# A change to a kernel

A Trainium2 kernel in Tile for eight cores. Each change is traced through the code before it is run; then its result is given, and at the end why.

## The inputs

From the reference program:

~~~python
kernel_name = 'mk_seq_postln_d2_jaxref_r8_a78cc7'
~~~

The reference program's inputs, by name, type and shape, before any split over the cores:

~~~text
L0_attn_x: bfloat16 [32, 256, 128]
L0_attn_Wqkv: bfloat16 [384, 128]
L0_attn_Wo: bfloat16 [128, 128]
L0_ffn_Wr: bfloat16 [128, 8]
L0_ffn_W1: bfloat16 [8, 128, 512]
L0_ffn_W2: bfloat16 [8, 512, 128]
L1_attn_Wq: bfloat16 [128, 1024]
L1_attn_Wk: bfloat16 [128, 256]
L1_attn_Wv: bfloat16 [128, 256]
L1_attn_Wo: bfloat16 [1024, 128]
L1_ffn_g1: bfloat16 [128]
L1_ffn_Wq: bfloat16 [128, 128]
L1_ffn_Wdkv: bfloat16 [128, 64]
L1_ffn_Wuk: bfloat16 [64, 128]
L1_ffn_Wuv: bfloat16 [64, 128]
L1_ffn_Wo: bfloat16 [128, 128]
L1_ffn_g2: bfloat16 [128]
L1_ffn_gate_w: bfloat16 [128, 8]
L1_ffn_w1: bfloat16 [8, 128, 256]
L1_ffn_w2: bfloat16 [8, 256, 128]
~~~

## The kernel

This version passes the check below.

~~~python
from contextlib import ExitStack
import ml_dtypes
import numpy as np
import concourse.bass as bass
import concourse.tile as tile
from concourse import mybir
F32 = mybir.dt.float32
BF = mybir.dt.bfloat16
AF = mybir.ActivationFunctionType
OP = mybir.AluOpType
AX = mybir.AxisListType
BIG = float(2.0**60)
SCALE8 = 1.0 / 8**0.5
def input_shard_spec():
    return {}
def _constants():
    p = np.arange(128)
    c = {}
    c["ident"] = np.eye(128)
    slot = np.arange(32)
    s_hl, s_dup, s_b2, s_h = slot // 16, (slot // 8) % 2, (slot // 4) % 2, slot % 4
    col_h = p // 32
    e2 = np.zeros((128, 2, 128))
    ind = np.zeros((128, 2, 32))
    for b2 in range(2):
        e = ((s_dup == 0) & (s_b2 == b2))[:, None] & (s_h[:, None] == col_h[None, :])
        e2[:, b2, :] = np.tile(e, (4, 1))
        ind[:, b2, :] = (col_h[:, None] == s_h[None, :]) & (s_b2 == b2)[None, :]
    c["e2"] = e2.reshape(128, 256)
    c["ind"] = ind.reshape(128, 64)
    r = p % 32
    c["rs"] = (r[:, None] == (p % 32)[None, :]).astype(float)
    k = np.arange(32)
    c["um1"] = np.where(k[None, :] > r[:, None], BIG, 0.0)
    c["um2"] = np.where(r[:, None] > k[None, :], BIG, 0.0)
    c["vmask"] = (col_h[:, None] == ((p // 8) % 4)[None, :]).astype(float)
    c["tri"] = (p[:, None] <= p[None, :]).astype(float)
    c["umq"] = np.where(p[None, :] > p[:, None], -BIG, 0.0)
    c["umk"] = np.where(p[:, None] > p[None, :], -BIG, 0.0)
    f = {}
    f["ident"] = np.eye(128)
    f["delta"] = (r[:, None] == k[None, :]).astype(float)
    f["cmask"] = (((p // 8) % 4)[:, None] == np.arange(4)[None, :]).astype(float)
    f["hmask"] = (col_h[:, None] == np.arange(4)[None, :]).astype(float)
    f["csel"] = np.where(r >= 16, -1.0, 0.0)[:, None]
    return c, f
PATTERNS = [
    [(0, 0, 0), (0, 1, 256), (0, 7, 480)],
    [(0, 2, 0), (0, 6, 192), (0, 3, 256), (0, 5, 416)],
    [(1, 0, 0), (1, 1, 256), (1, 7, 480)],
    [(1, 2, 0), (1, 6, 192), (1, 3, 256), (1, 5, 416)],
    [(0, 4, 0), (1, 4, 128)],
]
PWIDTH = [512, 512, 512, 512, 256]
POOL_SQUARES = (0, 2)
def kernel(tc, ins, outs):
    nc = tc.nc
    out = outs[0]
    dbg = list(outs[1:])
    V, S, G, T = nc.vector, nc.scalar, nc.gpsimd, nc.tensor
    def bc(ap, axis, n):
        a = ap.unsqueeze(axis)
        sh = list(a.shape)
        sh[axis] = n
        return a.to_broadcast(sh)
    def dump(k, h, ap):
        if len(dbg) > k:
            nc.sync.dma_start(out=dbg[k][:, 4 * h : 4 * h + 4, :], in_=ap)
    cb, cf = _constants()
    cbn, cfn = list(cb), list(cf)
    cb_np = np.concatenate([cb[n] for n in cbn], axis=1).astype(ml_dtypes.bfloat16)
    cf_np = np.concatenate([cf[n] for n in cfn], axis=1).astype(np.float32)
    cb_d = nc.inline_tensor(cb_np, name="cst_b")
    cf_d = nc.inline_tensor(cf_np, name="cst_f")
    low_np = np.zeros((8, 8), np.float32)
    for i in range(8):
        low_np[i, :i] = 1.0
    low_d = nc.inline_tensor(low_np, name="cst_low")
    pid = nc.sync.partition_id()
    with ExitStack() as es:
        es.enter_context(nc.allow_low_precision("bf16 operands"))
        es.enter_context(nc.allow_non_contiguous_dma("small loads"))
        cp = es.enter_context(tc.sbuf_pool(name="const", bufs=1))
        wp = es.enter_context(tc.sbuf_pool(name="work", bufs=1))
        rp = es.enter_context(tc.sbuf_pool(name="round", bufs=2))
        sp = es.enter_context(tc.sbuf_pool(name="small", bufs=2))
        ps = es.enter_context(tc.psum_pool(name="ps", bufs=4))
        S.preload_act_table_set("natural_log_exp_and_others")
        cbt = cp.tile([128, cb_np.shape[1]], BF, name="cbt")
        cft = cp.tile([128, cf_np.shape[1]], F32, name="cft")
        x_tm = [cp.tile([128, 4, 128], BF, name=f"x_tm{h}") for h in range(2)]
        wqkv_tm = cp.tile([128, 3, 128], BF, name="wqkv_tm")
        wo0_tm = cp.tile([128, 128], BF, name="wo0_tm")
        nc.scalar.dma_start(out=wqkv_tm[:], in_=ins["L0_attn_Wqkv"][:, :].rearrange("(c p) d -> p c d", p=128))
        nc.scalar.dma_start(out=cbt[:], in_=cb_d[:, :])
        nc.scalar.dma_start(out=cft[:], in_=cf_d[:, :])
        for h in range(2):
            nc.sync.dma_start(
                out=x_tm[h][:],
                in_=ins["L0_attn_x"][bass.ds(pid * 2 + 16 * h, 2), :, :].rearrange("b (h p) d -> p (b h) d", p=128),
            )
        nc.sync.dma_start(out=wo0_tm[:], in_=ins["L0_attn_Wo"][:, :])
        C, Fc = {}, {}
        o = 0
        for n in cbn:
            w = cb[n].shape[1]
            C[n] = cbt[:, o : o + w]
            o += w
        o = 0
        for n in cfn:
            w = cf[n].shape[1]
            Fc[n] = cft[:, o : o + w]
            o += w
        ones_b = cp.tile([128, 128], BF, name="ones_b")
        V.memset(ones_b[:], 1.0)
        def load(name, shape, src):
            t = cp.tile(shape, BF, name=name)
            nc.sync.dma_start(out=t[:], in_=src)
            return t
        wr = load("wr", [128, 8], ins["L0_ffn_Wr"][:, :])
        w1 = load("w1", [128, 8, 512], ins["L0_ffn_W1"][:, :, :].rearrange("e d f -> d e f"))
        w2 = load("w2", [128, 8, 4, 128], ins["L0_ffn_W2"][:, :, :].rearrange("e (f p) d -> p e f d", p=128))
        wq1 = load("wq1", [128, 1024], ins["L1_attn_Wq"][:, :])
        wk1 = load("wk1", [128, 256], ins["L1_attn_Wk"][:, :])
        wv1 = load("wv1", [128, 256], ins["L1_attn_Wv"][:, :])
        wo1 = load("wo1", [128, 8, 128], ins["L1_attn_Wo"][:, :].rearrange("(c p) d -> p c d", p=128))
        wqm = load("wqm", [128, 128], ins["L1_ffn_Wq"][:, :])
        wom = load("wom", [128, 128], ins["L1_ffn_Wo"][:, :])
        gw = load("gw", [128, 8], ins["L1_ffn_gate_w"][:, :])
        wdkv = cp.tile([128, 128], BF, name="wdkv")
        wuk = cp.tile([128, 128], BF, name="wuk")
        wuv = cp.tile([128, 128], BF, name="wuv")
        for r in range(2):
            nc.sync.dma_start(out=wdkv[:, 64 * r : 64 * r + 64], in_=ins["L1_ffn_Wdkv"][:, :])
            nc.sync.dma_start(out=wuk[64 * r : 64 * r + 64, :], in_=ins["L1_ffn_Wuk"][:, :])
            nc.sync.dma_start(out=wuv[64 * r : 64 * r + 64, :], in_=ins["L1_ffn_Wuv"][:, :])
        gg = cp.tile([128, 2], BF, name="gg")
        nc.sync.dma_start(out=gg[:, 0:1], in_=ins["L1_ffn_g1"][:].rearrange("(p o) -> p o", o=1))
        nc.sync.dma_start(out=gg[:, 1:2], in_=ins["L1_ffn_g2"][:].rearrange("(p o) -> p o", o=1))
        mw1 = load("mw1", [128, 8, 256], ins["L1_ffn_w1"][:, :, :].rearrange("e d f -> d e f"))
        mw2 = load("mw2", [128, 8, 2, 128], ins["L1_ffn_w2"][:, :, :].rearrange("e (f p) d -> p e f d", p=128))
        lowt = cp.tile([128, 8], F32, name="lowt")
        nc.sync.dma_start(out=lowt[:], in_=low_d[bass.ds(pid, 1), :].to_broadcast([128, 8]))
        ggf = cp.tile([128, 2], F32, name="ggf")
        G.tensor_copy(ggf[:], gg[:])
        wT = cp.tile([128, 4, 128], BF, name="wT")
        pt = ps.tile([128, 1024], BF, name="psb", tag="s0")
        for i in range(3):
            T.transpose(pt[:, i * 128 : (i + 1) * 128], wqkv_tm[:, i, :], C["ident"])
        V.tensor_copy(wT[:, 0:3].rearrange("p a b -> p (a b)"), pt[:, 0:384])
        pt = ps.tile([128, 1024], BF, name="psb", tag="s1")
        T.transpose(pt[:, 0:128], wo0_tm[:], C["ident"])
        V.tensor_copy(wT[:, 3, :], pt[:, 0:128])
        wkd = cp.tile([128, 4, 2, 64], BF, name="wkd")
        G.tensor_copy(wkd[:], bc(wk1[:].rearrange("p (n d) -> p n d", d=64), 2, 2))
        cnt_every = [None, None]
        def half(h):
            def wt(shape, dt, name, tag=None):
                return wp.tile(shape, dt, name=f"{name}{h}", tag=f"{tag or name}{h}")
            def st(shape, dt, name):
                return sp.tile(shape, dt, name=f"{name}{h}", tag=f"{name}{h}", bufs=1)
            def bank():
                return ps.tile([128, 512], F32, name=f"pss{h}", tag=f"s{h}")
            def bank_bf():
                return ps.tile([128, 1024], BF, name=f"psb{h}", tag=f"s{h}")
            bankn = bank
            def attn8(q_fn, k_fn, v_lhs, v_rhs, softmax):
                QT = wt([128, 512], BF, "QT")
                KT = wt([128, 512], BF, "KT")
                pq, pk = bankn(), bankn()
                q_fn(pq[:])
                k_fn(pk[:])
                V.tensor_scalar(QT[:], pq[:], -SCALE8, None, OP.mult)
                S.copy(KT[:], pk[:])
                QKx = wt([128, 2, 2, 8, 4, 32], BF, "QKx", "A8")
                Qx, Kx = QKx[:, 0], QKx[:, 1]
                exps = [(QT, Qx), (KT, Kx)]
                if softmax:
                    QTl = wt([128, 512], BF, "QTl", "xb16")
                    V.scalar_tensor_tensor(QTl[:], pq[:], -SCALE8, QT[:], OP.mult, OP.subtract)
                    KTl = wt([128, 512], BF, "KTl", "xT")
                    V.tensor_tensor(KTl[:], pk[:], KT[:], OP.subtract)
                    Kxl = wt([128, 2, 8, 4, 32], BF, "Kxl", "C8")
                    exps.append((KTl, Kxl[:]))
                for src, dst in exps:
                    for hh in range(4):
                        V.tensor_scalar(
                            dst.rearrange("p b j h k -> p (b j) h k")[:, :, hh, :],
                            src[:].rearrange("p (a k) -> p a k", k=32),
                            Fc["cmask"][:, hh : hh + 1],
                            None,
                            OP.mult,
                        )
                mst = wt([128, 8, 4, 2], F32, "mst")
                for j in range(8):
                    wd = 32 * (j + 1)
                    for gp in range(2):
                        p2 = [bankn(), bankn()]
                        for b in range(2):
                            for i in range(2):
                                g = 2 * gp + i
                                rows = slice(32 * g, 32 * g + 32)
                                T.matmul(p2[i][:, b * wd : (b + 1) * wd], lhsT=Qx[rows, b, j].rearrange("p h k -> p (h k)"), rhs=KT[rows, b * 256 : b * 256 + wd], start=b == 0, stop=False)
                            for i in range(2):
                                g = 2 * gp + i
                                rows = slice(32 * g, 32 * g + 32)
                                T.matmul(p2[i][:, (b + 1) * wd - 32 : (b + 1) * wd], lhsT=C["rs"][rows, :], rhs=C["um1"][rows, :], start=False, stop=b == 1)
                        for i in range(2):
                            V.tensor_reduce(mst[:, j, 2 * gp + i, :], p2[i][:, 0 : 2 * wd].rearrange("p (b k) -> p b k", b=2), AX.X, OP.min)
                yield
                lam, lamS = [None], [None]
                def split():
                    hi = st([128, 256], BF, "hi")
                    V.tensor_copy(hi[:], lam[0][:])
                    ls = sp.tile([128, 256], BF, name=f"ls{h}", tag=f"ls{h}", bufs=2)
                    V.scalar_tensor_tensor(ls[:], hi[:], Fc["csel"], lam[0][:], OP.mult, OP.add)
                    lamS[0] = ls
                mm = st([128, 64, 4], F32, "mm")
                V.tensor_tensor(mm[:], bc(mst[:].rearrange("p j g b -> p (j g b)"), 2, 4), bc(Fc["hmask"], 1, 64), OP.mult)
                mx = wt([128, 8, 4, 4, 8], F32, "mx", "A4")
                mmv = mm[:].rearrange("p (a b) h -> p a (b h)", b=2)
                G.tensor_copy(mx[:].rearrange("p j g r c -> p (j g) r c"), bc(mmv, 2, 4))
                p = bank()
                for j in range(8):
                    T.matmul(p[:, j * 32 : (j + 1) * 32], lhsT=mx[:, j].rearrange("p g r c -> p (g r c)"), rhs=Fc["delta"], start=True, stop=True)
                lam[0] = sp.tile([128, 256], F32, name=f"lam{h}", tag=f"lam{h}")
                V.tensor_scalar(lam[0][:], p[:, 0:256], -1.0, 0.0 if softmax else 1.0, OP.mult, OP.add)
                split()
                Vx = wt([128, 16, 128], BF, "Vx")
                v4 = wt([v_lhs.shape[0], 16, 4, 32], BF, "v4", "A4")
                G.tensor_copy(v4[:], bc(v_lhs[:].rearrange("p (a k) -> p a k", k=32), 2, 4))
                for q in range(4):
                    p = bank()
                    for i in range(4):
                        bj = q * 4 + i
                        T.matmul(p[:, i * 128 : (i + 1) * 128], lhsT=v4[:, bj].rearrange("p a b -> p (a b)"), rhs=v_rhs, start=True, stop=True)
                    V.tensor_tensor(Vx[:, q * 4 : (q + 1) * 4, :], p[:].rearrange("p (a c) -> p a c", c=128), bc(C["vmask"], 1, 4), OP.mult)
                yield
                def weights(consume):
                    for pi, pat in enumerate(PATTERNS):
                        W = PWIDTH[pi]
                        n = len(pat)
                        w = rp.tile([128, 4, 512], BF, name=f"w{h}", tag=f"w{h}", bufs=2)
                        if not softmax:
                            L = rp.tile([128, 4, 512], F32, name=f"L{h}", tag=f"L{h}", bufs=1)
                        for gp in range(2):
                            p2 = [bankn(), bankn()]
                            for it, (b, j, off) in enumerate(pat):
                                wd = 256 - 32 * j
                                qs = slice(b * 256 + 32 * j, b * 256 + 256)
                                for i in range(2):
                                    rows = slice(64 * gp + 32 * i, 64 * gp + 32 * i + 32)
                                    ob = p2[i][:, off : off + wd]
                                    kx = Kx[rows, b, j].rearrange("p h k -> p (h k)")
                                    T.matmul(ob, lhsT=kx, rhs=QT[rows, qs], start=it == 0, stop=False)
                                    if softmax:
                                        T.matmul(ob, lhsT=kx, rhs=QTl[rows, qs], start=False, stop=False)
                                if softmax:
                                    for i in range(2):
                                        rows = slice(64 * gp + 32 * i, 64 * gp + 32 * i + 32)
                                        T.matmul(p2[i][:, off : off + wd], lhsT=Kxl[rows, b, j].rearrange("p h k -> p (h k)"), rhs=QT[rows, qs], start=False, stop=False)
                                for i in range(2):
                                    rows = slice(64 * gp + 32 * i, 64 * gp + 32 * i + 32)
                                    T.matmul(p2[i][:, off : off + 32], lhsT=C["rs"][rows, :], rhs=C["um2"][rows, :], start=False, stop=False)
                            for it, (b, j, off) in enumerate(pat):
                                wd = 256 - 32 * j
                                for i in range(2):
                                    rows = slice(64 * gp + 32 * i, 64 * gp + 32 * i + 32)
                                    T.matmul(p2[i][:, off : off + wd], lhsT=C["e2"][rows, b * 128 : (b + 1) * 128], rhs=lamS[0][rows, 32 * j : 256], start=False, stop=it == n - 1)
                            for i in range(2):
                                g = 2 * gp + i
                                if softmax:
                                    S.activation(w[:, g, 0:W], p2[i][:, 0:W], AF.Exp, scale=-1.0)
                                else:
                                    S.activation(L[:, g, 0:W], p2[i][:, 0:W], AF.Ln)
                        if not softmax:
                            S.activation(w[:, :, 0:W], L[:, :, 0:W], AF.Exp, scale=-1.0)
                            V.tensor_scalar(w[:, :, 0:W], w[:, :, 0:W], 1e6, None, OP.min)
                        consume(pi, pat, W, w)
                        yield
                def newton():
                    s = bank()
                    def consume(pi, pat, W, w):
                        w2t = rp.tile([128, 4, 512], BF, name=f"w2t{h}", tag=f"w2t{h}", bufs=1)
                        (G if pi in POOL_SQUARES else V).tensor_tensor(w2t[:, :, 0:W], w[:, :, 0:W], w[:, :, 0:W], OP.mult)
                        for src, base in ((w, 0), (w2t, 256)):
                            for it, (b, j, off) in enumerate(pat):
                                wd = 256 - 32 * j
                                for g in range(4):
                                    T.matmul(
                                        s[32 * g : 32 * g + 32, base + 32 * j : base + 256],
                                        lhsT=C["ind"][:, b * 32 : (b + 1) * 32],
                                        rhs=src[:, g, off : off + wd],
                                        start=pi == 0 and it == 0 and base == 0,
                                        stop=pi == 4 and it == 1 and base == 256,
                                        tile_position=(0, 32 * g),
                                    )
                    yield from weights(consume)
                    rec = st([128, 256], F32, "rec")
                    V.reciprocal(rec[:], s[:, 256:512])
                    u = st([128, 256], F32, "u")
                    V.scalar_tensor_tensor(u[:], s[:, 0:256], 1.0, rec[:], OP.subtract, OP.mult)
                    nl = sp.tile([128, 256], F32, name=f"lam{h}", tag=f"lam{h}")
                    V.tensor_tensor(nl[:], lam[0][:], u[:], OP.add)
                    lam[0] = nl
                    split()
                    yield
                if not softmax:
                    for _ in range(4):
                        yield from newton()
                od, dn = bank(), bank()
                def consume(pi, pat, W, w):
                    for it, (b, j, off) in enumerate(pat):
                        wd = 256 - 32 * j
                        sl = slice(b * 256 + 32 * j, b * 256 + 256)
                        for dst, lhs in ((od, None), (dn, C["vmask"][:, 0:32])):
                            for g in range(4):
                                T.matmul(
                                    dst[32 * g : 32 * g + 32, sl],
                                    lhsT=Vx[:, b * 8 + j, 32 * g : 32 * g + 32] if lhs is None else lhs,
                                    rhs=w[:, g, off : off + wd],
                                    start=pi == 0 and it == 0,
                                    stop=pi == 4 and it == 1,
                                    tile_position=(0, 32 * g),
                                )
                yield from weights(consume)
                ld = wt([128, 512], F32, "ld", "acc")
                S.activation(ld[:], dn[:], AF.Ln)
                S.activation(ld[:], ld[:], AF.Exp, scale=-1.0)
                V.tensor_tensor(ld[:], od[:], ld[:], OP.mult)
                oT = wt([128, 2, 512], BF, "oT")
                V.tensor_copy(oT[:, 0], ld[:])
                V.tensor_tensor(oT[:, 1], ld[:], oT[:, 0], OP.subtract)
                return oT
            def out_proj(oT, w, z, x):
                p = bank()
                for i in range(4):
                    for r in range(2):
                        T.matmul(p[:, i * 128 : (i + 1) * 128], lhsT=oT[:, r, i * 128 : (i + 1) * 128], rhs=w, start=r == 0, stop=r == 1)
                V.tensor_tensor(z[:].rearrange("p a b -> p (a b)"), p[:], x[:].rearrange("p a b -> p (a b)"), OP.add)
            def stats(z):
                s6 = st([128, 4, 6], F32, "s6")
                mv = st([128, 4, 2], F32, "mv")
                for i in range(4):
                    V.bn_stats(s6[:, i, :], z[:, i, :])
                    V.bn_aggr(mv[:, i, :], s6[:, i, :])
                return mv
            def rsqrt(dst, src, eps):
                V.tensor_scalar(dst, src, eps, None, OP.add)
                S.activation(dst, dst, AF.Ln)
                S.activation(dst, dst, AF.Exp, scale=-0.5)
            def layernorm(dst, z):
                mv = stats(z)
                rs = st([128, 4], F32, "rs")
                rsqrt(rs[:], mv[:, :, 1], 1e-5)
                for i in range(4):
                    V.tensor_scalar(dst[:, i, :], z[:, i, :], mv[:, i, 0:1], rs[:, i : i + 1], OP.subtract, OP.mult)
            def rms_norm(dst, z):
                mv = stats(z)
                rs = st([128, 4], F32, "rs")
                V.tensor_tensor(rs[:], mv[:, :, 0], mv[:, :, 0], OP.mult)
                V.tensor_tensor(rs[:], rs[:], mv[:, :, 1], OP.add)
                rsqrt(rs[:], rs[:], 1e-6)
                for i in range(4):
                    V.tensor_scalar(dst[:, i, :], z[:, i, :], rs[:, i : i + 1], None, OP.mult)
            def split_T(src, scale=None):
                p = bank()
                for i in range(4):
                    T.transpose(p[:, i * 128 : (i + 1) * 128], src[:, i, :], Fc["ident"])
                hi = wt([128, 512], BF, "hiT")
                lo = wt([128, 512], BF, "loT")
                if scale is None:
                    S.copy(hi[:], p[:])
                    V.tensor_tensor(lo[:], p[:], hi[:], OP.subtract)
                else:
                    S.activation(hi[:], p[:], AF.Copy, scale=scale)
                    V.scalar_tensor_tensor(lo[:], p[:], scale, hi[:], OP.mult, OP.subtract)
                return hi, lo
            def router(hi, lo, w):
                p = bank()
                for t in range(4):
                    ob = p[:, t * 8 : (t + 1) * 8]
                    T.matmul(ob, lhsT=hi[:, t * 128 : (t + 1) * 128], rhs=w, start=True, stop=False)
                    T.matmul(ob, lhsT=lo[:, t * 128 : (t + 1) * 128], rhs=w, start=False, stop=True)
                pv = p[:, 0:32].rearrange("p (t e) -> p t e", e=8)
                mx = st([128, 4], F32, "lmx")
                V.tensor_reduce(mx[:], pv, AX.X, OP.max)
                lm = st([128, 4, 8], F32, "lm")
                V.tensor_tensor(lm[:], pv, bc(mx[:], 2, 8), OP.subtract)
                oh = st([128, 4, 8], F32, "oh")
                V.tensor_scalar(oh[:], lm[:], 0.0, None, OP.is_ge)
                return lm, oh
            xT = wt([128, 512], BF, "xT")
            pt = bank_bf()
            for i in range(4):
                T.transpose(pt[:, i * 128 : (i + 1) * 128], x_tm[h][:, i, :], C["ident"])
            V.tensor_copy(xT[:], pt[:, 0:512])
            oT = yield from attn8(
                lambda ob: T.matmul(ob, lhsT=wT[:, 0, :], rhs=xT[:], start=True, stop=True),
                lambda ob: T.matmul(ob, lhsT=wT[:, 1, :], rhs=xT[:], start=True, stop=True),
                xT,
                wT[:, 2, :],
                False,
            )
            x1 = wt([128, 4, 128], F32, "x1", "xa")
            z = wt([128, 4, 128], F32, "z")
            out_proj(oT, wT[:, 3, :], z, x_tm[h])
            layernorm(x1, z)
            dump(0, h, x1[:])
            yield
            hiT, loT = split_T(x1)
            lm, oh = router(hiT, loT, wr[:])
            ex = st([128, 4, 8], F32, "ex")
            S.activation(ex[:], lm[:], AF.Exp)
            pm = st([128, 4], F32, "pm")
            V.tensor_reduce(pm[:], ex[:], AX.X, OP.add)
            V.reciprocal(pm[:], pm[:])
            ohb = st([128, 4, 8], BF, "ohb")
            V.tensor_copy(ohb[:], oh[:])
            p = bank()
            T.matmul(p[:, 0:32], lhsT=C["tri"], rhs=ohb[:].rearrange("p t e -> p (t e)"), start=True, stop=False)
            for t in range(3):
                T.matmul(p[:, (t + 1) * 8 : 32], lhsT=ones_b[:], rhs=bc(ohb[:, t, :], 1, 3 - t), start=False, stop=False)
            for t in range(4):
                T.matmul(p[:, 32:40], lhsT=ones_b[:], rhs=ohb[:, t, :], start=False, stop=t == 3)
            pos = wt([128, 5, 8], F32, "pos")
            V.tensor_copy(pos[:].rearrange("p t e -> p (t e)"), p[:, 0:40])
            cnt = wt([128, 8], F32, "cnt")
            V.tensor_copy(cnt[:], pos[:, 4, :])
            every = cp.tile([128, 8, 8], F32, name=f"every{h}")
            cnt_every[h] = every
            with tc.collective(replica_groups=[list(range(8))], shared_outs=[every[:]], sems=1) as cc:
                (recv,) = cc.sems
                cc.remote_dma_broadcast_einops(every[:], cnt[:], remote_sem=recv, repeat="R p f -> S p R f")
                cc.wait_inc(recv, 16, acquire=[every[:]])
            yield
            acc = bank()
            for e in range(8):
                pmask = bank()
                for t in range(4):
                    T.matmul(pmask[:, t * 128 : (t + 1) * 128], lhsT=ohb[:, t, e : e + 1].to_broadcast([128, 128]), rhs=C["ident"], start=True, stop=True)
                xm = rp.tile([128, 512], BF, name=f"xm{h}", tag=f"xm{h}", bufs=1)
                V.tensor_tensor(xm[:], pmask[:], hiT[:], OP.mult)
                for f2 in range(2):
                    hT = rp.tile([128, 2, 512], BF, name=f"hT{h}", tag=f"hT{h}", bufs=3)
                    for i in range(2):
                        f = 2 * f2 + i
                        p = bank()
                        T.matmul(p[:], lhsT=w1[:, e, f * 128 : (f + 1) * 128], rhs=xm[:], start=True, stop=True)
                        if i == 0:
                            V.tensor_scalar(hT[:, i, :], p[:], 0.0, None, OP.max)
                        else:
                            S.activation(hT[:, i, :], p[:], AF.Relu)
                    for i in range(2):
                        f = 2 * f2 + i
                        for t in range(4):
                            T.matmul(
                                acc[:, t * 128 : (t + 1) * 128],
                                lhsT=hT[:, i, t * 128 : (t + 1) * 128],
                                rhs=w2[:, e, f, :],
                                start=e == 0 and f == 0 and t == 0,
                                stop=e == 7 and f == 3 and t == 3,
                            )
                yield
            em = st([128, 8, 8], F32, "em")
            V.tensor_tensor(em[:], every[:], bc(lowt[:], 2, 8), OP.mult)
            base = st([128, 8], F32, "base")
            V.tensor_reduce(base[:], em[:].rearrange("p r e -> p e r"), AX.X, OP.add)
            if h == 1:
                tot = st([128, 8], F32, "tot")
                V.tensor_reduce(tot[:], cnt_every[0][:].rearrange("p r e -> p e r"), AX.X, OP.add)
                V.tensor_tensor(base[:], base[:], tot[:], OP.add)
            V.tensor_tensor(pos[:, 0:4], pos[:, 0:4], bc(base[:], 1, 4), OP.add)
            V.tensor_tensor(pos[:, 0:4], pos[:, 0:4], oh[:], OP.mult)
            posr = st([128, 4], F32, "posr")
            V.tensor_reduce(posr[:], pos[:, 0:4], AX.X, OP.add)
            kept = st([128, 4], F32, "kept")
            V.tensor_scalar(kept[:], posr[:], 1280.5, None, OP.is_lt)
            nk1 = st([128, 4], F32, "nk1")
            V.tensor_scalar(nk1[:], kept[:], -1.0, 2.0, OP.mult, OP.add)
            V.tensor_tensor(kept[:], kept[:], pm[:], OP.mult)
            x2 = wt([128, 4, 128], F32, "x2", "xb")
            z = wt([128, 4, 128], F32, "z")
            t1 = wt([128, 4, 128], F32, "t1", "acc")
            G.tensor_tensor(t1[:], x1[:], bc(nk1[:], 2, 128), OP.mult)
            V.tensor_tensor(z[:], acc[:].rearrange("p (t d) -> p t d", d=128), bc(kept[:], 2, 128), OP.mult)
            V.tensor_tensor(z[:], z[:], t1[:], OP.add)
            layernorm(x2, z)
            dump(1, h, x2[:])
            yield
            xb = wt([128, 4, 128], BF, "xb16")
            V.tensor_copy(xb[:], x2[:])
            pt = bank_bf()
            for i in range(4):
                T.transpose(pt[:, i * 128 : (i + 1) * 128], xb[:, i, :], C["ident"])
            x2T = wt([128, 512], BF, "x2T", "xT")
            V.tensor_copy(x2T[:], pt[:, 0:512])
            Q1 = wt([128, 8, 512], BF, "Q1", "A8")
            K1 = wt([128, 4, 512], BF, "K1", "A4")
            V1 = wt([128, 4, 4, 66], BF, "V1", "Vx")
            G.memset(V1[:, :, :, 64:65], 1.0)
            for c in range(8):
                p = bank()
                T.matmul(p[:], lhsT=wq1[:, c * 128 : (c + 1) * 128], rhs=x2T[:], start=True, stop=True)
                if c % 2 == 0:
                    V.tensor_scalar(Q1[:, c, :], p[:], 0.125, None, OP.mult)
                else:
                    S.activation(Q1[:, c, :], p[:], AF.Copy, scale=0.125)
            for n in range(4):
                p = bank()
                T.matmul(p[:], lhsT=wkd[:, n].rearrange("p a b -> p (a b)"), rhs=x2T[:], start=True, stop=True)
                S.copy(K1[:, n, :], p[:])
            for q in range(2):
                p = bank()
                for i in range(2):
                    t = q * 2 + i
                    T.matmul(p[:, i * 256 : (i + 1) * 256], lhsT=x2T[:, t * 128 : (t + 1) * 128], rhs=wv1[:], start=True, stop=True)
                S.copy(V1[:, q * 2 : q * 2 + 2, :, 0:64], p[:].rearrange("p (t n d) -> p t n d", t=2, n=4))
            yield
            mst1 = wt([128, 2, 2, 2, 8], F32, "mst1")
            for b in range(2):
                for qb in range(2):
                    per = 4 if qb == 0 else 2
                    kw = 128 * (qb + 1)
                    for c0 in range(0, 8, per):
                        p2 = [bank(), bank()]
                        for ci in range(per):
                            c = c0 + ci
                            for par in range(2):
                                rows = slice(64 * par, 64 * par + 64)
                                T.matmul(
                                    p2[par][:, ci * kw : (ci + 1) * kw],
                                    lhsT=Q1[rows, c, b * 256 + qb * 128 : b * 256 + qb * 128 + 128],
                                    rhs=K1[rows, c // 2, b * 256 : b * 256 + kw],
                                    start=ci == 0,
                                    stop=False,
                                )
                        for par in range(2):
                            pv = p2[par][:].rearrange("p (c k) -> p c k", k=kw)
                            T.matmul(pv[:, :, kw - 128 : kw], lhsT=C["ident"], rhs=bc(C["umq"], 1, per), start=False, stop=True)
                            V.tensor_reduce(mst1[:, b, qb, par, c0 : c0 + per], pv, AX.X, OP.max)
                yield
            mneg = wt([128, 128], BF, "mneg")
            G.memset(mneg[:, 64:128], 0.0)
            V.tensor_scalar(mneg[:, 0:64], mst1[:].rearrange("p a b c d -> p (a b c d)"), -1.0, None, OP.mult)
            pt = bank_bf()
            T.transpose(pt[:, 0:128], mneg[:], C["ident"])
            mT = wt([128, 128], BF, "mT")
            V.tensor_copy(mT[:], pt[:, 0:128])
            ctx = wt([128, 4, 1024], BF, "ctx", "C8")
            for b in range(2):
                for npair in range(2):
                    PY, PX = {}, {}
                    rows2 = [slice(0, 64), slice(64, 128)]
                    mcol = lambda qb, par, c: C["ident"][:, (((b * 2 + qb) * 2) + par) * 8 + c : (((b * 2 + qb) * 2) + par) * 8 + c + 1].to_broadcast([128, 128])
                    py = [bankn(), bankn()]
                    for ni in range(2):
                        n = 2 * npair + ni
                        for par in range(2):
                            T.matmul(
                                py[par][:, ni * 256 : ni * 256 + 256],
                                lhsT=K1[rows2[par], n, b * 256 : b * 256 + 128],
                                rhs=Q1[rows2[par], 2 * n : 2 * n + 2, b * 256 : b * 256 + 128],
                                start=ni == 0,
                                stop=False,
                            )
                    for par in range(2):
                        for k4 in range(4):
                            c = 4 * npair + k4
                            T.matmul(py[par][:, k4 * 128 : (k4 + 1) * 128], lhsT=mcol(0, par, c), rhs=mT[:], start=False, stop=False)
                        T.matmul(py[par][:].rearrange("p (c k) -> p c k", k=128), lhsT=C["ident"], rhs=bc(C["umk"], 1, 4), start=False, stop=True)
                        P = rp.tile([128, 2, 2, 128], BF, name=f"P{h}", tag=f"P{h}", bufs=6)
                        S.activation(P[:].rearrange("p a c k -> p (a c k)"), py[par][:], AF.Exp)
                        PY[par] = P
                    for ni in range(2):
                        n = 2 * npair + ni
                        px = [bankn(), bankn()]
                        for kb in range(2):
                            for par in range(2):
                                T.matmul(
                                    px[par][:, kb * 256 : kb * 256 + 256],
                                    lhsT=K1[rows2[par], n, b * 256 + kb * 128 : b * 256 + kb * 128 + 128],
                                    rhs=Q1[rows2[par], 2 * n : 2 * n + 2, b * 256 + 128 : b * 256 + 256],
                                    start=kb == 0,
                                    stop=False,
                                )
                        for par in range(2):
                            pv = px[par][:].rearrange("p (b c k) -> p b c k", b=2, c=2)
                            for ci in range(2):
                                T.matmul(pv[:, :, ci, :], lhsT=mcol(1, par, 2 * n + ci), rhs=bc(mT[:], 1, 2), start=False, stop=False)
                            T.matmul(pv[:, 1], lhsT=C["ident"], rhs=bc(C["umk"], 1, 2), start=False, stop=True)
                            P = rp.tile([128, 2, 2, 128], BF, name=f"P{h}", tag=f"P{h}", bufs=6)
                            S.activation(P[:].rearrange("p a c k -> p (a c k)"), px[par][:], AF.Exp)
                            PX[(ni, par)] = P
                    for ni in range(2):
                        n = 2 * npair + ni
                        for qb in range(2):
                            pv = bank()
                            for ci in range(2):
                                for par in range(2):
                                    hh = ci * 2 + par
                                    for kb in range(qb + 1):
                                        T.matmul(
                                            pv[:, hh * 65 : hh * 65 + 65],
                                            lhsT=PY[par][:, ni, ci, :] if qb == 0 else PX[(ni, par)][:, kb, ci, :],
                                            rhs=V1[:, 2 * b + kb, n, 0:65],
                                            start=kb == 0,
                                            stop=kb == qb,
                                        )
                            pvv = pv[:, 0:260].rearrange("p (h d) -> p h d", d=65)
                            rc = st([128, 4], F32, "rc")
                            V.reciprocal(rc[:], pvv[:, :, 64])
                            V.tensor_tensor(
                                ctx[:, 2 * b + qb, n * 256 : (n + 1) * 256].rearrange("p (h d) -> p h d", d=64),
                                pvv[:, :, 0:64],
                                bc(rc[:], 2, 64),
                                OP.mult,
                            )
                    yield
            x3 = wt([128, 4, 128], F32, "x3", "xa")
            z = wt([128, 4, 128], F32, "z")
            po = bank()
            for t in range(4):
                pt = bank_bf()
                for c in range(8):
                    T.transpose(pt[:, c * 128 : (c + 1) * 128], ctx[:, t, c * 128 : (c + 1) * 128], C["ident"])
                cT = rp.tile([128, 8, 128], BF, name=f"cT{h}", tag=f"hT{h}", bufs=3)
                if t % 2 == 0:
                    S.copy(cT[:].rearrange("p a b -> p (a b)"), pt[:])
                else:
                    V.tensor_copy(cT[:].rearrange("p a b -> p (a b)"), pt[:])
                for c in range(8):
                    T.matmul(po[:, t * 128 : (t + 1) * 128], lhsT=cT[:, c, :], rhs=wo1[:, c, :], start=c == 0, stop=c == 7)
            V.tensor_tensor(z[:].rearrange("p a b -> p (a b)"), po[:], x2[:].rearrange("p a b -> p (a b)"), OP.add)
            layernorm(x3, z)
            dump(2, h, x3[:])
            yield
            h1 = wt([128, 4, 128], F32, "h1", "z")
            rms_norm(h1, x3)
            h1hi, h1lo = split_T(h1, scale=ggf[:, 0:1])
            cT2 = wt([128, 512], BF, "cT2")
            p = bank()
            for r, hh in enumerate((h1hi, h1lo)):
                T.matmul(p[:], lhsT=wdkv[:], rhs=hh[:], start=r == 0, stop=r == 1)
            V.tensor_copy(cT2[:], p[:])
            V.tensor_tensor(cT2[64:128, :], p[64:128, :], cT2[64:128, :], OP.subtract)
            def q1f(ob):
                for r, hh in enumerate((h1hi, h1lo)):
                    T.matmul(ob, lhsT=wqm[:], rhs=hh[:], start=r == 0, stop=r == 1)
            oT = yield from attn8(q1f, lambda ob: T.matmul(ob, lhsT=wuk[:], rhs=cT2[:], start=True, stop=True), cT2, wuv[:], True)
            x4 = wt([128, 4, 128], F32, "x4", "xb")
            out_proj(oT, wom[:], x4, x3)
            dump(3, h, x4[:])
            yield
            h2 = wt([128, 4, 128], F32, "h2", "z")
            rms_norm(h2, x4)
            hiT, loT = split_T(h2, scale=ggf[:, 1:2])
            lm, oh = router(hiT, loT, gw[:])
            l2 = st([128, 4, 8], F32, "l2")
            V.scalar_tensor_tensor(l2[:], oh[:], -1e30, lm[:], OP.mult, OP.add)
            m2 = st([128, 4], F32, "m2")
            V.tensor_reduce(m2[:], l2[:], AX.X, OP.max)
            oh2 = st([128, 4, 8], F32, "oh2")
            V.tensor_tensor(oh2[:], l2[:], bc(m2[:], 2, 8), OP.is_ge)
            e2 = st([128, 4], F32, "e2")
            S.activation(e2[:], m2[:], AF.Exp)
            g1 = st([128, 4], F32, "g1")
            V.tensor_scalar(g1[:], e2[:], 1.0, None, OP.add)
            V.reciprocal(g1[:], g1[:])
            g2 = st([128, 4], F32, "g2")
            V.tensor_tensor(g2[:], g1[:], e2[:], OP.mult)
            gate = st([128, 4, 8], F32, "gate")
            V.tensor_tensor(oh[:], oh[:], bc(g1[:], 2, 8), OP.mult)
            V.tensor_tensor(oh2[:], oh2[:], bc(g2[:], 2, 8), OP.mult)
            V.tensor_tensor(gate[:], oh[:], oh2[:], OP.add)
            yield
            yield "silu"
            acc = wt([128, 4, 128], F32, "acc")
            G.tensor_tensor(acc[:], x3[:], x4[:], OP.add)
            for e in range(8):
                hT = rp.tile([128, 2, 512], BF, name=f"hS{h}", tag=f"hT{h}", bufs=3)
                for f in range(2):
                    p = bank()
                    T.matmul(p[:], lhsT=mw1[:, e, f * 128 : (f + 1) * 128], rhs=hiT[:], start=True, stop=True)
                    S.activation(hT[:, f, :], p[:], AF.Silu)
                p = bank()
                for t in range(4):
                    for f in range(2):
                        T.matmul(p[:, t * 128 : (t + 1) * 128], lhsT=hT[:, f, t * 128 : (t + 1) * 128], rhs=mw2[:, e, f, :], start=f == 0, stop=f == 1)
                for t in range(4):
                    V.scalar_tensor_tensor(acc[:, t, :], p[:, t * 128 : (t + 1) * 128], gate[:, t, e : e + 1], acc[:, t, :], OP.mult, OP.add)
                yield
            yield "end"
            mine = wt([128, 4, 128], BF, "mine", "xb16")
            layernorm(mine, acc)
            allo = wt([128, 8, 512], BF, "allo", "C8")
            with tc.collective(replica_groups=[list(range(8))], shared_outs=[allo[:]], sems=1) as cc:
                (recv,) = cc.sems
                cc.remote_dma_broadcast_einops(allo[:], mine[:].rearrange("p a b -> p (a b)"), remote_sem=recv, repeat="R p f -> S p R f")
                cc.wait_inc(recv, 16, acquire=[allo[:]])
            ov = out[16 * h : 16 * h + 16, :, :].rearrange("b (h p) d -> p (b h) d", p=128)
            av = allo[:].rearrange("p r (t d) -> p (r t) d", d=128)
            for r in range(4):
                eng = nc.sync if r % 2 == 0 else nc.scalar
                eng.dma_start(out=ov[:, 8 * r : 8 * r + 8], in_=av[:, 8 * r : 8 * r + 8])
            yield
        run = [half(0), half(1)]
        def until(h, mark):
            for y in run[h]:
                if y == mark:
                    return
        until(0, "silu")
        until(1, "silu")
        live = [0, 1]
        while live:
            for h in list(live):
                y = next(run[h], "stop")
                if y in ("end", "stop"):
                    live.remove(h)
        S.preload_act_table_set("natural_log_exp_and_others")
        for h in range(2):
            until(h, None)
~~~

## The check

Each version is built for the chip and then run in the instruction-level simulator with its race detector on. The run must end, and the outputs must be finite and agree with the reference within bounds. A version can fail by a data race, a semaphore race, a deadlock, NaN or inf, wrong values, a read of memory that it has not written, or a refusal by the build. The simulator fills memory that was never written with NaN and refuses most reads of bytes that still belong to an earlier tile. Tile gives a tile its slot at its first write; tiles of one tag take their slots in the order in which the code first writes them, while other ready work may be reordered; a deadlock over slots is found when the kernel is built.

## Change 1, to the kernel above

~~~diff
--- before.py
+++ after.py
@@ -144,11 +144,11 @@
         ggf = cp.tile([128, 2], F32, name="ggf")
         G.tensor_copy(ggf[:], gg[:])
         wT = cp.tile([128, 4, 128], BF, name="wT")
-        pt = ps.tile([128, 1024], BF, name="psb", tag="s0")
+        pt = ps.tile([128, 1024], BF, name="psb", tag="n", bufs=4)
         for i in range(3):
             T.transpose(pt[:, i * 128 : (i + 1) * 128], wqkv_tm[:, i, :], C["ident"])
         V.tensor_copy(wT[:, 0:3].rearrange("p a b -> p (a b)"), pt[:, 0:384])
-        pt = ps.tile([128, 1024], BF, name="psb", tag="s1")
+        pt = ps.tile([128, 1024], BF, name="psb", tag="n", bufs=4)
         T.transpose(pt[:, 0:128], wo0_tm[:], C["ident"])
         V.tensor_copy(wT[:, 3, :], pt[:, 0:128])
         wkd = cp.tile([128, 4, 2, 64], BF, name="wkd")
@@ -160,9 +160,11 @@
             def st(shape, dt, name):
                 return sp.tile(shape, dt, name=f"{name}{h}", tag=f"{name}{h}", bufs=1)
             def bank():
-                return ps.tile([128, 512], F32, name=f"pss{h}", tag=f"s{h}")
+                return ps.tile([128, 512], F32, name=f"pss{h}", tag="n", bufs=4)
+            def held():
+                return ps.tile([128, 512], F32, name=f"psa{h}", tag=f"a{h}", bufs=2)
             def bank_bf():
-                return ps.tile([128, 1024], BF, name=f"psb{h}", tag=f"s{h}")
+                return ps.tile([128, 1024], BF, name=f"psb{h}", tag="n", bufs=4)
             bankn = bank
             def attn8(q_fn, k_fn, v_lhs, v_rhs, softmax):
                 QT = wt([128, 512], BF, "QT")
@@ -279,7 +281,7 @@
                         consume(pi, pat, W, w)
                         yield
                 def newton():
-                    s = bank()
+                    s = held()
                     def consume(pi, pat, W, w):
                         w2t = rp.tile([128, 4, 512], BF, name=f"w2t{h}", tag=f"w2t{h}", bufs=1)
                         (G if pi in POOL_SQUARES else V).tensor_tensor(w2t[:, :, 0:W], w[:, :, 0:W], w[:, :, 0:W], OP.mult)
@@ -308,7 +310,7 @@
                 if not softmax:
                     for _ in range(4):
                         yield from newton()
-                od, dn = bank(), bank()
+                od, dn = held(), held()
                 def consume(pi, pat, W, w):
                     for it, (b, j, off) in enumerate(pat):
                         wd = 256 - 32 * j
@@ -434,15 +436,15 @@
                 cc.remote_dma_broadcast_einops(every[:], cnt[:], remote_sem=recv, repeat="R p f -> S p R f")
                 cc.wait_inc(recv, 16, acquire=[every[:]])
             yield
-            acc = bank()
+            acc = held()
             for e in range(8):
                 pmask = bank()
                 for t in range(4):
                     T.matmul(pmask[:, t * 128 : (t + 1) * 128], lhsT=ohb[:, t, e : e + 1].to_broadcast([128, 128]), rhs=C["ident"], start=True, stop=True)
-                xm = rp.tile([128, 512], BF, name=f"xm{h}", tag=f"xm{h}", bufs=1)
+                xm = rp.tile([128, 512], BF, name=f"xm{h}", tag="xm", bufs=2)
                 V.tensor_tensor(xm[:], pmask[:], hiT[:], OP.mult)
                 for f2 in range(2):
-                    hT = rp.tile([128, 2, 512], BF, name=f"hT{h}", tag=f"hT{h}", bufs=3)
+                    hT = rp.tile([128, 2, 512], BF, name=f"hT{h}", tag="hT", bufs=4)
                     for i in range(2):
                         f = 2 * f2 + i
                         p = bank()
@@ -569,7 +571,7 @@
                             c = 4 * npair + k4
                             T.matmul(py[par][:, k4 * 128 : (k4 + 1) * 128], lhsT=mcol(0, par, c), rhs=mT[:], start=False, stop=False)
                         T.matmul(py[par][:].rearrange("p (c k) -> p c k", k=128), lhsT=C["ident"], rhs=bc(C["umk"], 1, 4), start=False, stop=True)
-                        P = rp.tile([128, 2, 2, 128], BF, name=f"P{h}", tag=f"P{h}", bufs=6)
+                        P = rp.tile([128, 2, 2, 128], BF, name=f"P{h}", tag="P", bufs=8)
                         S.activation(P[:].rearrange("p a c k -> p (a c k)"), py[par][:], AF.Exp)
                         PY[par] = P
                     for ni in range(2):
@@ -589,7 +591,7 @@
                             for ci in range(2):
                                 T.matmul(pv[:, :, ci, :], lhsT=mcol(1, par, 2 * n + ci), rhs=bc(mT[:], 1, 2), start=False, stop=False)
                             T.matmul(pv[:, 1], lhsT=C["ident"], rhs=bc(C["umk"], 1, 2), start=False, stop=True)
-                            P = rp.tile([128, 2, 2, 128], BF, name=f"P{h}", tag=f"P{h}", bufs=6)
+                            P = rp.tile([128, 2, 2, 128], BF, name=f"P{h}", tag="P", bufs=8)
                             S.activation(P[:].rearrange("p a c k -> p (a c k)"), px[par][:], AF.Exp)
                             PX[(ni, par)] = P
                     for ni in range(2):
@@ -619,12 +621,12 @@
                     yield
             x3 = wt([128, 4, 128], F32, "x3", "xa")
             z = wt([128, 4, 128], F32, "z")
-            po = bank()
+            po = held()
             for t in range(4):
                 pt = bank_bf()
                 for c in range(8):
                     T.transpose(pt[:, c * 128 : (c + 1) * 128], ctx[:, t, c * 128 : (c + 1) * 128], C["ident"])
-                cT = rp.tile([128, 8, 128], BF, name=f"cT{h}", tag=f"hT{h}", bufs=3)
+                cT = rp.tile([128, 8, 128], BF, name=f"cT{h}", tag="hT", bufs=4)
                 if t % 2 == 0:
                     S.copy(cT[:].rearrange("p a b -> p (a b)"), pt[:])
                 else:
@@ -678,7 +680,7 @@
             acc = wt([128, 4, 128], F32, "acc")
             G.tensor_tensor(acc[:], x3[:], x4[:], OP.add)
             for e in range(8):
-                hT = rp.tile([128, 2, 512], BF, name=f"hS{h}", tag=f"hT{h}", bufs=3)
+                hT = rp.tile([128, 2, 512], BF, name=f"hS{h}", tag="hT", bufs=4)
                 for f in range(2):
                     p = bank()
                     T.matmul(p[:], lhsT=mw1[:, e, f * 128 : (f + 1) * 128], rhs=hiT[:], start=True, stop=True)
@@ -705,18 +707,32 @@
                 eng.dma_start(out=ov[:, 8 * r : 8 * r + 8], in_=av[:, 8 * r : 8 * r + 8])
             yield
         run = [half(0), half(1)]
-        def until(h, mark):
-            for y in run[h]:
-                if y == mark:
+        def step(h, n=1):
+            for _ in range(n):
+                if done[h]:
                     return
-        until(0, "silu")
-        until(1, "silu")
+                if next(run[h], "silu") == "silu":
+                    done[h] = True
+        done = [False, False]
+        step(0, 2)
+        for i in range(5):
+            for k in range(6):
+                step(0)
+                if k == 4 and i < 2:
+                    step(1)
+            if i >= 2:
+                step(1, 2)
+        while not done[0]:
+            step(0)
+            step(1)
+        while not done[1]:
+            step(1)
         live = [0, 1]
         while live:
             for h in list(live):
-                y = next(run[h], "stop")
-                if y in ("end", "stop"):
+                if next(run[h], "end") == "end":
                     live.remove(h)
         S.preload_act_table_set("natural_log_exp_and_others")
         for h in range(2):
-            until(h, None)
+            for _ in run[h]:
+                pass
~~~

### Trace

1. The diff, hunk by hunk.
 - Preamble `pt` tiles: PSUM tags `s0`/`s1` become the shared tag `n`, `bufs=4`.
 - `bank()` and `bank_bf()`: tag `n`, `bufs=4`, for both halves. New `held()`: tag `a0` or `a1`, `bufs=2`.
 - `newton`'s `s`, then `od, dn`, the expert `acc`, and `po` move to `held()`.
 - `xm`: tag `xm`, `bufs=2`, shared. `hT`, `cT` and `hS`: tag `hT`, `bufs=4`, shared. `P`: tag `P`, `bufs=8`, shared (two sites).
 - Driver: `until` is replaced by `step` with a `done` list; the halves are interleaved before the "silu" mark. The tail loops are rewritten.

2. Space. PSUM tiles are `[128, 512]` F32 or `[128, 1024]` BF, 2048 bytes per partition each, which is one bank. Tags: 4 + 2 + 2 = 8 banks, and the Trainium skill gives PSUM 8 banks per partition. The old tags also took 4 + 4. In SBUF, `xm` stays at 2 × 1024 bytes, `hT` falls from 6 to 4 slots of 2048, and `P` falls from 12 to 8 slots of 1024, so use shrinks by 8 KiB. Every site of a tag gives the same `bufs`. It fits.

3. Does an `n` bank stay live across a `yield`, so that the other half's tiles queue behind it?
 - Opening of `attn8`: `pq, pk` are read by `QT`, `KT`, and with softmax by `QTl`, `KTl`, before the next bank is asked for. Live: 2.
 - `mst` loop: `p2` is written and reduced by `V.tensor_reduce` in the same trip. Live: 2. The `yield` follows the loop.
 - `lam` and `Vx`: one `p`, read at once.
 - `weights`: both `p2` are read by `S.activation` before `consume`, and `yield` follows.
 - Router, `pos`, `pmask`, expert `p`: each is read before the `yield` closing its trip. `pmask` is read by `xm`'s multiply before `p` is first written.
 - Second attention: `py` is finished by the exps, `px` likewise, `pv` by the `ctx` multiply; the `yield` comes after all three.
 - `po` loop: `pt` is copied to `cT` in its trip. MoE: each `p` is read in its trip.

 The highest count is 2 out of 4, and none crosses a `yield`.

4. Tiles that do cross yields are `s`, `od`, `dn` and `acc`, which are all on `held()`. Does any half need three at once? For half 0: `s` of newton 1 is read by `rec` and `u`, then newton 2 takes the next slot, and so on to newton 4. `od` and `dn` are first written in the later `consume` at pi=0, after all four `s` have had their last read. Both slots are then in use, and `ld` reads `dn` and then `od`. Next `acc` takes one slot, read into `z`; then `po`, read into `z`; then the softmax `od, dn`. The highest count is exactly 2. First-write order agrees with the `tile()` order: the consume loop visits `od` before `dn`.

5. Shared SBUF tags. Could half 1's `P` tiles be stuck behind half 0's? One npair trip writes 2 `PY` and 4 `PX`, so 6 live, and all are read by the `pv` matmuls before the `yield`. With 8 slots, tiles 0–5 belong to one trip; if the next trip is the other half's, its tiles are 6–11, and tile 8 needs one early slot back. That release hangs only on matmuls earlier in code, whose `pv` banks are also earlier in tag `n`. `xm` has 1 live inside a trip; `hT`, `cT` and `hS` have 1 each, and none crosses a `yield`.

6. Can the four ordered tags form a cycle together? Take the earliest unfinished instruction in code order. Its data come from earlier code. If it needs a slot, steps 3 to 5 show that fewer than `bufs` tiles of that tag still have readers at or after it, so a slot is already released or releasable. Reordering other ready work cannot hold a later tile of a tag ahead of an earlier one. No cycle is available.

7. The driver, counted. The first `attn8` yields once after `mst`, once after `Vx`, 5+1 per newton (24), then 5: 31. The yield after `x1` is the 32nd. `step(0, 2)` brings half 0 past `Vx`. Each `i` gives 6 steps, so i=0..3 are the four newtons and i=4 ends at `x1`. Half 1 gets one step at i=0, k=4 and one at i=1, k=4, then two after each of i=2,3,4: 8 in all. At its first step half 0 still holds `s`, in tag `a0`, while half 1 takes only `n` banks. From there both move one step per round, so half 0 leads by 24.

8. Does half 1 read `cnt_every[0]` before it is set? `cnt_every[h] = every` runs in half 0 in the segment right after its 32nd yield, its 33rd step. Half 1 reaches `tot` only beyond its own 33rd step, 24 rounds later. The name is set, and the read is on a tile that half 0's `cc.wait_inc(recv, 16, acquire=[every[:]])` acquires earlier. Closed.

9. Marks. `next(run[h], "silu") == "silu"` sets `done[h]`, and `if done[h]: return` stops any step past it. `done` is bound before the first call. The plain `yield` ahead of `yield "silu"` returns None and is simply one more step. The live loop removes a half at "end"; the last loops run `mine`, the collective and the stores. Collective order stays count 0, count 1, output 0, output 1, identical on all eight cores.

10. Does interleaving mix any state between halves? `wt` and `st` tags and `w`, `L`, `w2t`, `lam`, `ls` carry `{h}`. `lam`, `lamS`, `rows2`, `mcol` and `s` are locals of each generator, and `consume` binds its own. The driver's `h` is not the parameter of `half`. Nothing is mixed.

11. PSUM flags. Could the other half's `start=True` clear bits of a half-finished group? The Trainium skill says that clear covers one whole 2 KiB bank on the quadrants written. Every open group across a `yield` is in an `a` bank belonging to one half, and `n` groups close before their trip's read. `s`'s columns 256–511, written without `start`, still follow the `start` write of the same quadrant. Row-tile pairs keep `p2[0]` and `p2[1]` as two live tiles, hence two banks. Operands and engines of every instruction are as before.

12. Weighing. No fault was found. The riskiest new access is the pairing of `od, dn` on a two-slot tag after `s`; it is closed by `V.scalar_tensor_tensor(u[:], s[:, 0:256], ...)`, the last read of `s`, ahead of `od`'s first write. Next is `P` with 8 slots for 6 live tiles, closed by the `yield` standing after the `pv` matmuls. The forecast is a pass; the remaining doubt is a slot deadlock at the build.

Verdict before the run: it passes the check (chance of passing: 88 in 100).

### Result

The version passed the check.

## Why change 1 passed

A near version deadlocked:

~~~text
concourse.bass_interp.DeadlockException: Deadlock detected!
Tile V11_7075 (needed by I-7076, InstMemset from kernel.py::503) is waiting for a slot of tag 'Vx1' of pool 'work' (bufs=1); all of that tag's slots are held by Vx1_1468.
Tile psa0_5851 (needed by I-5925, InstMatmult from kernel.py::320) is waiting for a slot of tag 'a' of pool 'ps' (bufs=3); all of that tag's slots are held by psa0_5850, psa1_5638, psa1_5639.
Tile w1_6323 (needed by I-6357, InstActivation from kernel.py::279) is waiting for a slot of tag 'w' of pool 'round' (bufs=3); all of that tag's slots are held by w0_5852, w0_6017, w0_6230.
[cut]
~~~

From that version to this one (the hunks that bear on the fault; 2 others are left out):

~~~diff
--- before.py
+++ after.py
@@ -161,9 +161,9 @@
                 return sp.tile(shape, dt, name=f"{name}{h}", tag=f"{name}{h}", bufs=1)
             def bank():
-                return ps.tile([128, 512], F32, name=f"pss{h}", tag="n", bufs=5)
+                return ps.tile([128, 512], F32, name=f"pss{h}", tag="n", bufs=4)
             def held():
-                return ps.tile([128, 512], F32, name=f"psa{h}", tag="a", bufs=3)
+                return ps.tile([128, 512], F32, name=f"psa{h}", tag=f"a{h}", bufs=2)
             def bank_bf():
-                return ps.tile([128, 1024], BF, name=f"psb{h}", tag="n", bufs=5)
+                return ps.tile([128, 1024], BF, name=f"psb{h}", tag="n", bufs=4)
             bankn = bank
             def attn8(q_fn, k_fn, v_lhs, v_rhs, softmax):
@@ -243,7 +243,7 @@
                         W = PWIDTH[pi]
                         n = len(pat)
-                        w = rp.tile([128, 4, 512], BF, name=f"w{h}", tag="w", bufs=3)
+                        w = rp.tile([128, 4, 512], BF, name=f"w{h}", tag=f"w{h}", bufs=2)
                         if not softmax:
-                            L = rp.tile([128, 4, 512], F32, name=f"L{h}", tag="L", bufs=2)
+                            L = rp.tile([128, 4, 512], F32, name=f"L{h}", tag=f"L{h}", bufs=1)
                         for gp in range(2):
                             p2 = [bankn(), bankn()]
~~~

A slot wait is the nearest danger, because `s`, `od`, `dn` and `acc` stay live across `yield` while the other half runs. The line that closes it is `name=f"psa{h}", tag=f"a{h}", bufs=2`: each half owns two banks and never needs a third at once. The `w{h}` tag, which the change leaves alone, keeps the weights apart too.

The near version shared both: `tag="a", bufs=3` and `tag="w", bufs=3`. With a lead of 24 steps, half 0 opens its softmax `od, dn` in its 53rd step, while half 1 is in its 29th, with its first attention's `od, dn` still open. Four banks are wanted from three. The message shows psa0_5851, half 0's `dn` (the number after psa0_5850, its `od`), waiting while psa0_5850, psa1_5638 and psa1_5639 hold tag 'a'. Half 0's matmuls into `dn` cannot run, so w0_5852, w0_6017 and w0_6230 keep all of tag 'w', and w1_6323 waits. Half 1 therefore cannot finish the sums that would release its two banks. The wait on 'Vx1' follows: half 1's `Vx` is still to be read.

The rule, taken from the code and the message, is that the slots of a shared tag should cover all halves' tiles that are live at one point of the code; with fewer, one half may wait for slots that the other cannot give back. The build finds this cycle, so no program exists.

On a chip. No chip run of this version is shown, and a pass in the simulator leaves that open.

The trace in hindsight. The forecast was right. Step 4 decided it: two live tiles per half on a two-slot tag of that half's own. Steps 3, 5 and 6 close the shared tags, whose tiles die before each `yield`; the near version's `a` tiles did not, and its `w` tiles, though read before each `yield` in the code, stayed held because the matmuls into `dn` that read them could not run. Recounted: 31 yields in the first attention, a lead of 24, 8 PSUM banks, 8 KiB saved. The result settles the remaining doubt about a slot deadlock at the build. Step 6 leaves the per-half `w`, `L` and `w2t` tags unexamined, and the near version's message has tag 'w' in the cycle. No step rested on left-out lines.

To carry over. When interleaved generators share a pool tag, count the tiles of all generators that stay live across a `yield`, and follow whether a tile held by one waits for a slot held by the other in a second shared tag.
